# A change to a kernel

A Trainium2 kernel in raw Bass. Each change is traced through the code before it is run; then its result is given, and at the end why.

## The inputs

From the reference program:

~~~python
kernel_name = 'mk_adaln_attn_ffn_d1_seqx_r4_8f3e18'
~~~

The reference program's inputs, by name, type and shape:

~~~text
x: float32 [2, 1024, 256]
itok_Sx32_0_1023: int32 [1024, 32]
condB_uprev: float32 [2]
condB_tauraws: float32 [2]
cond_256: float32 [2, 64]
condB_bn2: float32 [2]
cond_1024: float32 [2, 256]
mask_SxS_bk0: bool [1024, 1024]
mask_Sx32_bk1: bool [1024, 32]
L0_cond_Wq: float32 [256, 256]
L0_cond_bq: float32 [256]
L0_cond_Wk: float32 [256, 256]
L0_cond_bk: float32 [256]
L0_cond_Wv: float32 [256, 256]
L0_cond_bv: float32 [256]
L0_cond_Wo: float32 [256, 256]
L0_cond_bo: float32 [256]
L0_attn_W_kqv: float32 [768, 256]
L0_attn_b_kqv: float32 [768]
L0_attn_W_proj: float32 [256, 256]
L0_attn_b_proj: float32 [256]
L0_cond2_tau_ctx: float32 []
L0_cond2_Wg: float32 [256, 512]
L0_cond2_bg: float32 [256]
L0_cond2_Wn1: float32 [64, 256]
L0_cond2_bn1: float32 [64]
L0_cond2_Wsoma: float32 [256, 256]
L0_cond2_bsoma: float32 [256]
L0_cond2_Wtemp: float32 [256, 256]
L0_cond2_btemp: float32 [256]
L0_cond2_Wout: float32 [256, 256]
L0_cond2_gamma: float32 [256]
L0_cond2_beta: float32 [256]
L0_ffn_router_w: float32 [8, 256]
L0_ffn_rg: float32 [8, 256, 1024]
L0_ffn_ru: float32 [8, 256, 1024]
L0_ffn_rd: float32 [8, 1024, 256]
L0_ffn_sg: float32 [256, 2048]
L0_ffn_su: float32 [256, 2048]
L0_ffn_sd: float32 [2048, 256]
~~~

## The kernel

This version passes the check below. Parts that the changes do not touch are left out, as marked.

~~~python
from contextlib import ExitStack
import concourse.bass as bass
from concourse import mybir
ALU = mybir.AluOpType
ACT = mybir.ActivationFunctionType
AX = mybir.AxisListType
F32 = mybir.dt.float32
BF16 = mybir.dt.bfloat16
U8 = mybir.dt.uint8
I32 = mybir.dt.int32
U32 = mybir.dt.uint32
P = 128
B, S, D, H = 2, 1024, 256, 16
DH = D // H
T = B * S
DC = D // P
NT = S // P
HALF = 512
NH = S // HALF
# ... lines 20 to 36 left out
HUGE = 1e30
HN = D // 4
ND = 2
E, TOPK = 8, 2
I_R, I_S = 4 * D, 8 * D
# ... lines 42 to 48 stand in the diff
STACK_LOADS = 7
PAUSE = ("pause",)
GAP = [PAUSE] * 8
POOL_UNITS = (0, 1, 3, 4, 5, 7)
PV_LAG = 4
# ... lines 54 to 65 left out
COLUMNS_S, COLUMNS_R = I_S // P, I_R // P
CHUNKS = T // HALF
TPC = HALF // P
# ... lines 69 to 77 left out
    def __init__(self, handle, keys, step=1):
        self.handle, self.step = handle, step
        self.value = {k: (i + 1) * step for i, k in enumerate(keys)}
        self.total = len(self.value) * step
    def after(self, key):
        return self.handle, self.value[key]
# ... lines 84 to 91 left out
    def tile(self, key):
        return self.tiles[self.turn[key][0]]
# ... lines 94 to 96 left out
    def emptied(self, key):
        i, n = self.turn[key]
        return self.empty[i], n + 1
# ... lines 100 to 106 left out
class Waits:
    def __init__(self, engine):
        self.engine, self.known = engine, {}
    def wait_ge(self, mark):
        handle, value = mark
        if value > self.known.get(id(handle), 0):
            self.known[id(handle)] = value
            self.engine.wait_ge(handle, value)
# ... lines 115 to 173 left out
def flat(units):
    return [v for u in units for v in (u if isinstance(u, list) else [u]) if v != PAUSE]
def mix_plan(b):
    plan = []
# ... lines 178 to 187 left out
def spread(items, lo, hi, cost):
    total = sum(cost(u) for u in items)
    at, out = 0.0, []
# ... lines 191 to 194 left out
def cut(items, share, cost):
    total, at, k = sum(cost(u) for u in items), 0.0, 0
# ... lines 197 to 210 left out
def max_stream(n):
# ... lines 212 to 215 left out
    mine, after = of_job(n + 1), of_job(n + 2)
    if n:
        mine = cut(mine, 1 - LEAD, max_cost)[1]
    after = cut(after, 1 - LEAD, max_cost)[0]
# ... lines 220 to 224 left out
def first_plan():
    products = sorted(projection(0, 0), key=lambda u: u[4])
    n = len(products) // 2
    plan = products[:n]
    for g in range(GROUPS):
        plan += [("count", g)] + products[n + g:n + g + 1]
    plan = with_splits(plan, SPLIT_FIRST)
    stored = plan.index(("third", *products[n - 1][1:]))
    plan = plan[:stored + 1] + [("stack", 0)] + plan[stored + 1:] + [("lam",)]
    rows = [(0, t, half) for half in range(NH) for t in range(NT)]
# ... lines 235 to 274 left out
def attention_plan():
    plan = []
# ... lines 277 to 279 left out
    for i in range(len(queue) + PV_LAG):
# ... lines 281 to 283 left out
        last = units_of(n)
# ... lines 285 to 312 left out
        while steps and (u >= last - 1 or steps[0][0] < ends[u]):
            now += flat([steps.pop(0)[1]])
# ... lines 315 to 330 left out
            elif kt == 0 and (m or half):
                plan.append(("o", m, 0) if half else ("o", m - 1, 1))
        while late and i >= late[0][0]:
            plan.append(late.pop(0)[1])
# ... lines 335 to 341 stand in the diff
        plan.append(("gu", "s", tc, i))
        if i:
            plan.append(("down", "s", tc, i - 1))
# ... lines 345 to 351 stand in the diff
    others += [outputs(1, 1)[k:k + NH] for k in (0, NH)] + mix_plan(1)
    plan = shared_plan(0, others) + shared_plan(1, others) + flat(others)
    plan += [("eload", 0), ("eload", 1)] + shared_plan(2, route_plan(1)) + [("fetch", 0)]
    for x in range(E):
        for i in range(COLUMNS_R):
            plan.append(("gu", "e", x, i))
            if i:
                plan.append(("down", "e", x, i - 1))
            if i == 3 and x + 1 < E:
                plan.append(("fetch", x + 1))
        plan.append(("down", "e", x, COLUMNS_R - 1))
        if x + 2 < E:
            plan.append(("eload", x + 2))
        plan.append(("eout", x))
# ... lines 366 to 382 stand in the diff
        def sem(name):
            return ctx.enter_context(nc.semaphore(name))
        def signal(name, keys, step=1):
            return Signal(sem(name), keys, step)
# ... lines 387 to 392 left out
        parts = dram("parts", [2, B, 2, PARTS, DH, H, S], BF16)
# ... lines 394 to 397 left out
        slots_in = dram("slots_in", [SLOTS, D], F32)
        slots_out = dram("slots_out", [SLOTS + 1, D], F32)
# ... lines 400 to 402 left out
        def of(*kinds):
            return [u for u in PLAN if u[0] in kinds]
        wide = [ctx.enter_context(nc.psum_tensor(f"wide{i}", [P, 2 * HALF], F32)) for i in range(3)]
        bank = [ctx.enter_context(nc.psum_tensor(f"bank{i}", [P, HALF], F32)) for i in range(2)]
# ... lines 407 to 420 left out
        BT = Psum(bank, [sem(f"tail_full{i}") for i in range(2)], [sem(f"tail_empty{i}") for i in range(2)], tail_uses())
        SC = Psum(wide[:2], [sem(f"wide_full{i}") for i in range(2)], [sem(f"wide_empty{i}") for i in range(2)],
                  score_uses())
        PV = Psum([pv_bank], [None], [sem("pv_empty")], [u[1:] for u in of("o")])
        ACC = Psum(wide[2:], [None], [sem("acc_empty")], [("acc", *u[1:3]) for u in of("down") if u[3] == 0])
# ... lines 426 to 429 left out
        F = dict(ident=cf[:, 0:P], iota_e=cf[:, P:P + E], slot_e=cf[:, P + E:P + 2 * E])
# ... lines 431 to 454 left out
        logit = carve(B * NT, E)
# ... lines 456 to 459 left out
        got = [w[:, c] for w in (w_soma, w_temp, w_g) for c in range(w.shape[1])]
# ... lines 461 to 533 left out
        COLS, ROWS_B = I_S // BLOCKS, COLUMNS_S // BLOCKS
        w_ffn = s2("ffn", [P, BLOCKS, 3, DC * COLS])
        wsg, wsu = ([w_ffn[:, k, z].rearrange("p (c m) -> p c m", c=DC) for k in BLOCK_AT] for z in range(2))
        wsd = [w_ffn[:, k, 2].rearrange("p (i n) -> p i n", n=D) for k in BLOCK_AT]
        sil = s2("sil", [P, 2, HALF])
        act_s = s2("act_s", [P, 3, HALF])
        best_f = s2("best_f", [P, B * NT, TOPK])
        lmax = s2("lmax", [P, B * NT])
        pick = s2("pick", [P, TOPK, B * NT, E])
        mask = s2("mask", [P, B * NT, E], BF16)
        before = s2("before", [P, B * NT + 1, E], BF16)
        far = s2("far", [P, B * NT, E])
        slot = s2("slot", [P, TOPK, B * NT])
        slot_w = s2("slot_w", [P, TOPK, B * NT], U32)
        slot_r = s2("slot_r", [P, TOPK, B * NT], U32)
        gain = s2("gain", [P, TOPK, B * NT])
        gsum = s2("gsum", [P, B * NT])
        xg = s2("xg", [P, 2, 3, D])
        xgT = s2("xgT", [P, 2, DC, CAP])
        e_out = s2("e_out", [P, 2, 3, D])
# ... lines 554 to 560 stand in the diff
        in_y1, in_hT = columns_of(y1), columns_of(hT[:, :, S:T])
        in_gate = [w_kqv[:].rearrange("p c m -> p (c m)")[:, 0:S], tabs.bitcast(F32)]
        MIX = [dict(ctx=in_y1, gate=in_gate, gated=in_gate, tr=[in_y1, in_gate], soma=in_hT, mod=in_hT, h1=in_gate[0][0:HN],
                    junk=[spare[:, k * D:(k + 1) * D] for k in range(2)]),
               dict(ctx=in_big[0], gated=in_big[1], tr=in_big[2:4], soma=in_big[4], gate=in_big[5], mod=in_big[6],
                    h1=big_at(14, 1)[0:HN], junk=[e_out[:, k, 0] for k in range(2)])]
        def w_slot(k):
            o = 3 * 2 * S * k
            g, u, dn = (big[:, o + j * 2 * S:o + (j + 1) * 2 * S] for j in range(3))
            return (g.rearrange("p (c m) -> p c m", c=DC), u.rearrange("p (c m) -> p c m", c=DC),
                    dn.rearrange("p (i n) -> p i n", i=I_R // P))
# ... lines 572 to 578 left out
        PRODUCTS = {ab: [u for u in of("product") if u[1:3] == ab] for ab in ((0, 0), (0, 1), (1, 0), (1, 1))}
        SET = {u[1:]: i % (SETS if ab != (0, 0) else SETS_FIRST) for ab, us in PRODUCTS.items() for i, u in enumerate(us)}
# ... lines 581 to 614 left out
        cut_d = signal("dve_cut", range(B))
# ... lines 616 to 625 left out
        prep_d = signal("dve_prep", ["add", "alpha", "bmax", "sub0", "sub1", "sum", "inv", "bw0", "bw1"])
        ln_d = signal("dve_ln", [(u, k) for u in of("stat", "ln", "hnorm", "rms")
                                 for k in dict(stat=range(2), ln=range(1), hnorm=["inv"] * (u[-1] == 0) + [*range(TPC), "gain", "shift"],
                                               rms=range(2))[u[0]]])
        stat_a = signal("act_stat", [k for u in of("ln", "square", "rms")
                                     for k in ([(*u, t) for t in range(NT)] if u[0] == "square" else [u])])
        route_d = signal("dve_route", ["zero"] + [(b, k) for b in range(B) for k in (
            "lmax", "minus", "top", "best", "best_f", "sum", "inv", "gain0", "gain1", "pick0", "pick1",
            "mask", *range(NT), "far", "map", "mul0", "slot0", "w0", "r0", "mul1", "slot1", "w1", "r1")])
# ... lines 635 to 641 stand in the diff
        eo_done = [signal(f"store_expert{k}", [(x, j) for x in range(k, E, 2) for j in range(2)], 16) for k in range(2)]
        n_got = len(got)
# ... lines 644 to 650 stand in the diff
        for u in ATT:
            if u[0] == "score":
                prob_at[u[1:]] = len(prob_use)
                prob_use.append(("pv", u[1], *place(*u[1:])[0:2]))
        def heads_of(ap):
# ... lines 656 to 672 left out
        OUTS = {(att, b): [u for u in of("resid" if att else "y") if u[1] == b] for att in range(2) for b in range(B)}
# ... lines 674 to 676 left out
        NORMED = {(b, g): (("hnorm", b, g), "shift") for b in range(B) for g in range(NT // TPC)}
        IN_JUNK = {u: i for i, u in enumerate([u for u in of("max") if JOBS[u[1]][0] == 0])}
        JUNKED = list(IN_JUNK)
        COUNTED = ("count", GROUPS - 1)
        def parts_stored(att, b, mcs=range(DC)):
            last = {SET[u[1:]]: u for u in PRODUCTS[att, b] if u[4] in mcs}
            return [parts_done[k].after((*u[1:], PARTS - 1)) for k, u in last.items()]
        def unit_ready(n, u):
            if on_diagonal(n, *place(n, u)[0:2]):
# ... lines 686 to 692 stand in the diff
        GU = {u: i for i, u in enumerate(GUS)}
        GUS_S = [u for u in GUS if u[1] == "s"]
        SHARED = {u: i for i, u in enumerate(GUS_S)}
        ph2.close()
        block = ctx.enter_context(nc.Block())
        @block.sync
        def _(e):
            w = Waits(e)
            def fetch_in(name, dst, src):
                e.dma_start(dst, src).then_inc(load[name].handle, 16)
# ... lines 703 to 712 left out
            def load_block(k):
                for dst, name in ((wsg, "sg"), (wsu, "su")):
                    e.dma_start(dst[k], chunks(A[name])[:, :, k * COLS:(k + 1) * COLS]).then_inc(ffn_in[k].handle, 16)
                e.dma_start(wsd[k], chunks(A["sd"])[:, k * ROWS_B:(k + 1) * ROWS_B]).then_inc(ffn_in[k].handle, 16)
            def division(u):
                kind = u[0]
                if kind == "num":
# ... lines 720 to 731 left out
                    for rows, src in heads:
                        e.dma_start(den[rows], src[DH].rearrange("(a t) -> a t", a=DH)).then_inc(den_in.handle, 16)
                    for rows, src in heads:
                        e.dma_start(o_norm[rows, c], src[0:DH]).then_inc(num_in[c].handle, 16)
# ... lines 736 to 744 left out
            for u in ATT:
                kind = u[0]
                if kind == "third":
                    _, att, b, qk, mc, h = u
                    k = SET[u[1:]]
                    for part, buf in enumerate(SPLIT[att, b][k][1:]):
                        w.wait_ge((BK.emptied(("product", *u[1:])), split_a.after(("middle", *u[1:])),
                                   split_p.after(u))[part])
                        dst = parts[att, b, qk, part, :, mc * H // DC:(mc + 1) * H // DC, h * HALF:(h + 1) * HALF]
                        e.dma_start(dst.rearrange("d h t -> h d t"), buf).then_inc(parts_done[k].handle, 16)
                elif kind == "stack":
# ... lines 756 to 758 left out
                    for mark in parts_stored(att, b, [q * DC // NQ]):
                        w.wait_ge(mark)
# ... lines 761 to 789 left out
                elif kind == "zero":
# ... lines 791 to 794 left out
                    if u[1] == 0:
                        e.dma_start(slots_out[SLOTS:SLOTS + 1, :], zeros[0:1, 0:D]).then_inc(zero_done.handle, 16)
                elif kind == "kb_load":
                    _, b, t = u
                    for mark in parts_stored(0, 1):
                        w.wait_ge(mark)
# ... lines 801 to 805 left out
                elif kind == "kw_load":
                    _, b, t, half = u
                    cols = slice(half * HALF, (half + 1) * HALF)
                    for mark in parts_stored(0, 0):
                        w.wait_ge(mark)
# ... lines 811 to 856 left out
            for mark in attention_done:
                w.wait_ge(mark)
            for k in range(EARLY, BLOCKS):
                load_block(k)
            for u in TAIL:
                kind = u[0]
                if kind == "eload":
                    x = u[1]
                    if x < 2:
                        for mark in mixer_done:
                            w.wait_ge(mark)
                    else:
                        w.wait_ge(down_done("e", x - 2, COLUMNS_R - 1))
                    for dst, name in zip(expert_w[x % 2], ("rg", "ru", "rd")):
                        e.dma_start(dst, chunks(A[name][x])).then_inc(expert_in[x % 2].handle, 16)
                elif kind in ("num", "inv"):
                    division(u)
                elif kind == "fetch":
                    x = u[1]
                    for b in range(B):
                        w.wait_ge(sent[b].end)
                    if x >= 2:
                        w.wait_ge(BT.filled(("xT", x - 2, DC - 1)))
                    rows = slots_in[x * CAP:(x + 1) * CAP, :]
                    e.dma_start(xg[:, x % 2, 0:2], rows[0:2 * P, :].rearrange("(t p) n -> p t n", p=P)
                                ).then_inc(xg_in[x % 2].handle, 16)
                    e.dma_start(xg[0:CAP - 2 * P, x % 2, 2], rows[2 * P:CAP, :]).then_inc(xg_in[x % 2].handle, 16)
                elif kind == "eout":
                    x = u[1]
                    w.wait_ge(ACC.emptied(("acc", "e", x)))
                    rows = slots_out[x * CAP:(x + 1) * CAP, :]
# ... lines 888 to 897 stand in the diff
            w = Waits(e)
            e.memset(v_aug[:, :, :, DH:DH + 1], 1.0).then_inc(const_done.handle, 1)
            w.wait_ge(const_done.after("ones"))
            e.memset(rowmax[:], -3e38).then_inc(const_done.handle, 1)
            w.wait_ge(const_done.end)
            w.wait_ge(load["small"].end)
            for att in range(2):
                if att:
                    w.wait_ge(scaled.after("b0"))
                e.tensor_scalar(bcol[:, 2 * att], bcol[:, 2 * att], SCALE, None, ALU.mult).then_inc(scaled.handle, 1)
            def times(u):
                w.wait_ge(num_in[u[3]].after((*u[1:], 2 * QUAD - 1)))
                w.wait_ge(inv_in.after((*u[1:], 2 * QUAD - 1)))
                e.tensor_tensor(o_norm[:, u[3]], o_norm[:, u[3]], inv_b, ALU.mult).then_inc(times_p.handle, 1)
            for u in ATT:
# ... lines 913 to 920 left out
                elif u[0] == "kw_sum" and u[1] == 0:
# ... lines 922 to 925 left out
                    e.tensor_tensor(o, o, listed_w[t % 2], ALU.add).then_inc(weight_p.handle, 1)
# ... lines 927 to 929 left out
                elif u[0] == "times":
                    times(u)
                elif u[0] == "score" and to_pool(*u[1:]):
# ... lines 933 to 935 left out
                    e.tensor_tensor(p, p, weight_of(*u[1:]), ALU.mult).then_inc(weigh_p.handle, 1)
                elif u[0] == "score" and u[1:] in capped_p.value:
                    first = first_of(u[1], *place(*u[1:])[0:2])
                    p = prob_tile(u[1:])[:, :, first:first + P]
# ... lines 940 to 947 stand in the diff
                    w.wait_ge(route_d.after((b, "w1")))
                    w.wait_ge(ln_d.after(NORMED[b, 1]))
                    w.wait_ge(zero_done.end)
                    for t in range(b * NT, (b + 1) * NT):
                        for k in range(TOPK):
                            e.indirect_dma_start(
                                out=slots_in, out_offset=bass.IndirectOffsetOnAxis(ap=slot_w[:, k, t:t + 1], axis=0),
                                in_=h_tok[:, t], in_offset=None, bounds_check=SLOTS - 1,
                                oob_is_err=False).then_inc(sent[b].handle, 16)
                elif u[0] == "gather":
                    t = u[1]
                    for k in range(TOPK):
                        g = got_of[t, k]
                        if t == 0 and k == 0:
                            for mark in [eo.end for eo in eo_done] + [route_d.after((B - 1, "r1")), zero_done.end] + mixer_done:
                                w.wait_ge(mark)
                        if t >= AHEAD:
                            w.wait_ge(comb_d.after((t - AHEAD, k)))
                        e.indirect_dma_start(
                            out=got[g], out_offset=None, in_=slots_out,
# ... lines 968 to 970 left out
        def _(e):
# ... lines 972 to 988 left out
            def mix(u):
# ... lines 990 to 998 left out
                if kind == "n1":
                    if b:
                        w.wait_ge(ring(TOKS[b * NT - 1]).filled(TOKS[b * NT - 1]))
                    else:
                        w.wait_ge(BK.filled(V[1, 1][-1]))
                        w.wait_ge(BK.filled(PRODUCTS[1, 1][-1]))
                        for mark in parts_stored(1, 1):
                            w.wait_ge(mark)
# ... lines 1007 to 1021 left out
                elif kind == "tok":
                    w.wait_ge(ring(u).filled(u))
                    e.activation(h_tok[:, u[2]], ring(u).tile(u)[:, 0:D], ACT.Copy).then_inc(ring(u).empty_sem(u), 1)
# ... lines 1025 to 1045 left out
            for u in ATT:
                kind = u[0]
                if kind == "product":
# ... lines 1049 to 1061 left out
                    elif (att, b) == (1, 1):
                        for mark in parts_stored(1, 0):
                            w.wait_ge(mark)
# ... lines 1065 to 1103 left out
                elif kind == "kw":
# ... lines 1105 to 1116 left out
                    if b == 0:
                        for mark in parts_stored(0, 0):
                            w.wait_ge(mark)
# ... lines 1120 to 1128 left out
                elif kind == "score":
# ... lines 1130 to 1136 left out
                    for mark in prob_vacant(u[1:]):
                        w.wait_ge(mark)
# ... lines 1139 to 1165 left out
            for mark in attention_done:
                w.wait_ge(mark)
            for u in TAIL:
# ... lines 1169 to 1171 left out
                elif kind == "soft":
                    lg = logit[:, u[1] * NT:(u[1] + 1) * NT]
                    w.wait_ge(route_d.after((u[1], "minus")))
                    e.activation(lg, lg, ACT.Exp).then_inc(route_a.handle, 1)
                elif kind == "gu":
                    n = HALF if u[1] == "s" else CAP
                    w.wait_ge(SC.filled(u))
                    i = GU[u]
# ... lines 1180 to 1187 stand in the diff
                    for t in range(TPC):
                        i = e.activation(y[:, tc * TPC + t], acc[:, t * D:(t + 1) * D], ACT.Copy)
                    i.then_inc(ACC.empty_sem(("acc", "s", tc)), 1)
                elif kind == "fetch":
                    x = u[1]
                    for c in range(DC):
                        w.wait_ge(BT.filled(("xT", x, c)))
                        if x >= 2:
                            w.wait_ge(SC.filled(("gu", "e", x - 2, COLUMNS_R - 1)))
                        e.activation(xgT[:, x % 2, c], BT.tile(("xT", x, c))[:, 0:CAP],
                                     ACT.Copy).then_inc(BT.empty_sem(("xT", x, c)), 1)
        @block.vector
        def _(e):
# ... lines 1201 to 1206 left out
            e.tensor_scalar(wrap, key, 0.0, float(S), ALU.is_lt, ALU.mult).then_inc(si, 1)
            w.wait_ge(index_d.after("neg"))
            e.tensor_tensor(key, key, wrap, ALU.add).then_inc(si, 1)
# ... lines 1210 to 1213 left out
            for n in range(2, NT):
                w.wait_ge(index_d.after(n - 1))
                e.scalar_tensor_tensor(out=key_hi, in0=key, scalar=float(n * P), in1=key_hi, op0=ALU.is_ge,
                                       op1=ALU.add).then_inc(si, 1)
            w.wait_ge(index_d.after(NT - 1))
            e.scalar_tensor_tensor(out=key_lo, in0=key_hi, scalar=-float(P), in1=key, op0=ALU.mult,
                                   op1=ALU.add).then_inc(si, 1)
            e.tensor_copy(listed, msk_u).then_inc(si, 1)
            w.wait_ge(index_d.after("listed"))
            e.tensor_scalar(listed, listed, -float(NT), float(NT), ALU.mult, ALU.add).then_inc(si, 1)
            w.wait_ge(index_d.after("far"))
            e.tensor_tensor(key_hi, key_hi, listed, ALU.add).then_inc(si, 1)
# ... lines 1226 to 1231 left out
            e.tensor_scalar(fl[2], fl[1], LAMBDA_MAX, None, ALU.mult).then_inc(sf, 1)
# ... lines 1233 to 1235 left out
            e.tensor_scalar(fl[4], fl[3], -1.0, 1.0, ALU.mult, ALU.add).then_inc(sf, 1)
            w.wait_ge(flag_d.after("dense"))
            e.tensor_scalar(fl[5], fl[3], NEG, None, ALU.mult).then_inc(sf, 1)
# ... lines 1239 to 1241 left out
            for b in range(B):
                e.tensor_scalar(cut[:, b], C["ident"], fl[5][:, b:b + 1], None, ALU.mult).then_inc(cut_d.handle, 1)
            sl, sr = ln_d.handle, route_d.handle
            def emptied(*u):
                return ring(u).emptied(u)
            def mix(u):
                kind = u[0]
                if kind == "mixprep":
                    w.wait_ge(gate_a.after("exp_tau"))
                    sx = prep_d.handle
                    e.tensor_scalar(ex[:, 0:3], ex[:, 0:3], 1.0, None, ALU.add).then_inc(sx, 1)
                    w.wait_ge(prep_d.after("add"))
# ... lines 1254 to 1260 left out
                    e.tensor_tensor(bsum[:, 0:DC], bw[:, 0:DC], bw[:, DC:2 * DC], ALU.add).then_inc(sx, 1)
# ... lines 1262 to 1264 left out
                    for d in range(ND):
                        e.tensor_tensor(bw[:, d * DC:(d + 1) * DC], bw[:, d * DC:(d + 1) * DC], bmax[:, 0:DC],
                                        ALU.mult).then_inc(sx, 1)
                elif kind == "ctx":
# ... lines 1269 to 1277 left out
                    e.tensor_tensor_scan(MIX[b]["ctx"][c], alpha[:, 0:1].broadcast_to([P, S]),
                                         xT[:, c, b * S:(b + 1) * S], 0.0, ALU.mult, ALU.add).then_inc(mix_d.handle, 1)
                elif kind == "gated":
# ... lines 1281 to 1283 left out
                    e.tensor_tensor(MIX[b]["gated"][mc], xT[:, mc, b * S:(b + 1) * S], MIX[b]["gate"][mc],
                                    ALU.mult).then_inc(mix_d.handle, 1)
                elif kind == "mul":
# ... lines 1287 to 1291 left out
                    e.scalar_tensor_tensor(out=MIX[b]["tr"][d][c], in0=MIX[b]["mod"][d], scalar=0.5, in1=MIX[b]["gated"][c],
                                           op0=ALU.add, op1=ALU.mult).then_inc(mix_d.handle, 1)
                elif kind == "scan":
# ... lines 1295 to 1297 left out
                    e.tensor_tensor_scan(tr, alpha[:, 1 + d:2 + d].broadcast_to([P, S]), tr, 0.0, ALU.mult,
                                         ALU.add).then_inc(mix_d.handle, 1)
                elif kind == "blend":
# ... lines 1301 to 1304 left out
                    e.tensor_scalar(tr, tr, bw[:, c:c + 1], None, ALU.mult).then_inc(mix_d.handle, 1)
                elif kind == "temporal":
# ... lines 1307 to 1310 left out
                    e.scalar_tensor_tensor(out=tr0, in0=tr1, scalar=bw[:, DC + c:DC + c + 1], in1=tr0,
                                           op0=ALU.mult, op1=ALU.add).then_inc(mix_d.handle, 1)
                elif kind == "inner":
# ... lines 1314 to 1317 left out
                    e.tensor_tensor(MIX[b]["soma"][mc], MIX[b]["soma"][mc], MIX[b]["gate"][mc], ALU.mult).then_inc(mix_d.handle, 1)
# ... lines 1319 to 1364 left out
            for u in ATT:
# ... lines 1366 to 1392 left out
                elif kind == "max":
# ... lines 1394 to 1396 left out
                    acc = rowmax[:, n % 2, h, qt, half:half + 1]
# ... lines 1398 to 1411 left out
                elif kind == "fin" and u[2] % 2 == 0:
# ... lines 1413 to 1416 left out
                    if k == 0:
                        for mark in [BK.emptied(v) for v in MAXES[n][-2:]]:
                            w.wait_ge(mark)
# ... lines 1420 to 1435 left out
                elif kind == "kb":
# ... lines 1437 to 1443 left out
                    e.tensor_scalar(bias[:, t, :], tab[:, t % 2, :] if b else count_row[TURNS.index(t) % ROW_BUFS], 0.0, fl[5][:, b:b + 1],
                                    ALU.is_equal, ALU.mult).then_inc(bias_d.handle, 1)
                elif kind == "kw_sum" and u[1]:
# ... lines 1447 to 1450 left out
                    e.scalar_tensor_tensor(out=o, in0=listed_w[t % 2],
                                           scalar=fl[3][:, b:b + 1], in1=o, op0=ALU.mult,
                                           op1=ALU.add).then_inc(weight_d.handle, 1)
                elif kind == "weigh":
                    _, n, v = u
                    p = prob_tile((n, v))
                    key_ = ("score", n, v)
                    w.wait_ge(exp_a.after(key_))
                    w.wait_ge(weight_ready(n, v))
                    for mark in prob_vacant((n, v)):
                        w.wait_ge(mark)
                    e.scalar_tensor_tensor(out=p, in0=heads_of(SC.tile(key_)[:]), scalar=HUGE, in1=weight_of(n, v),
                                           op0=ALU.min, op1=ALU.mult).then_inc(SC.empty_sem(key_), 1)
                elif kind in MIX_KINDS:
                    mix(u)
            for mark in attention_done:
                w.wait_ge(mark)
            e.memset(before[:, 0, :], 0.0).then_inc(sr, 1)
            for u in TAIL:
# ... lines 1470 to 1472 left out
                elif kind == "logit":
# ... lines 1474 to 1476 left out
                    w.wait_ge(BT.filled(u))
                    w.wait_ge(ln_d.after((("rms", b), 1)))
                    e.tensor_tensor(lg, BT.tile(u)[:, 0:NT * E].rearrange("p (t x) -> p t x", t=NT),
                                    rms[:, ts].unsqueeze(2).broadcast_to([P, NT, E]),
                                    ALU.mult).then_inc(BT.empty_sem(u), 1)
                    w.wait_ge(BT.emptied(u))
# ... lines 1483 to 1486 left out
                elif kind == "pick":
# ... lines 1488 to 1490 left out
                    w.wait_ge(route_a.after(("soft", b)))
# ... lines 1492 to 1499 left out
                    e.tensor_copy(best_f[:, ts], best[:, ts, 0:TOPK]).then_inc(sr, 1)
                    e.tensor_reduce(gsum[:, ts], top8[:, ts, 0:TOPK], AX.X, ALU.add).then_inc(sr, 1)
# ... lines 1502 to 1504 left out
                    for k in range(TOPK):
                        e.tensor_tensor(gain[:, k, ts], top8[:, ts, k], gsum[:, ts], ALU.mult).then_inc(sr, 1)
# ... lines 1507 to 1510 left out
                    e.tensor_tensor(mask[:, ts], pick[:, 0, ts], pick[:, 1, ts], ALU.add).then_inc(sr, 1)
                    w.wait_ge(route_d.after((b, "mask")))
                    for k, t in enumerate(tiles):
                        if k:
                            w.wait_ge(route_d.after((b, k - 1)))
                        e.tensor_tensor(before[:, t + 1], before[:, t], mask[:, t], ALU.add).then_inc(sr, 1)
                elif kind == "slots":
                    b = u[1]
                    ts = slice(b * NT, (b + 1) * NT)
                    pos = BT.tile(("pos", b))[:, 0:NT * E].rearrange("p (t x) -> p t x", t=NT)
                    w.wait_ge(BT.filled(("pos", b)))
                    e.tensor_scalar(far[:, ts], pos, float(CAP), FAR, ALU.is_ge, ALU.mult).then_inc(sr, 1)
                    e.tensor_tensor(slot_map[:, ts], pos, F["slot_e"].unsqueeze(1).broadcast_to([P, NT, E]),
                                    ALU.add).then_inc(BT.empty_sem(("pos", b)), 1)
                    w.wait_ge(route_d.after((b, "far")))
                    w.wait_ge(BT.emptied(("pos", b)))
                    e.tensor_tensor(slot_map[:, ts], slot_map[:, ts], far[:, ts], ALU.add).then_inc(sr, 1)
                    w.wait_ge(route_d.after((b, "map")))
                    for k in range(TOPK):
                        e.tensor_tensor(pick[:, k, ts], pick[:, k, ts], slot_map[:, ts], ALU.mult).then_inc(sr, 1)
                        w.wait_ge(route_d.after((b, f"mul{k}")))
                        e.tensor_reduce(slot[:, k, ts], pick[:, k, ts], AX.X, ALU.add).then_inc(sr, 1)
# ... lines 1533 to 1535 left out
                elif kind == "gu":
                    _, of_, x, i = u
                    n = HALF if of_ == "s" else CAP
                    j = GU[u]
                    gu = SC.tile(u)
                    if of_ == "s":
                        dst = act_s[:, SHARED[u] % 3]
# ... lines 1543 to 1549 stand in the diff
                            for mark in mixer_done:
                                w.wait_ge(mark)
                    w.wait_ge(silu_a.after(u))
                    e.tensor_tensor(dst, sil[:, j % 2, 0:n], gu[:, HALF:HALF + n], ALU.mult).then_inc(SC.empty_sem(u), 1)
                elif kind == "eout":
                    x = u[1]
                    acc = ACC.tile(("acc", "e", x))
                    w.wait_ge(acc_done.after(("e", x)))
                    if x >= 2:
                        w.wait_ge(eo_done[x % 2].after((x - 2, 1)))
                    else:
                        for mark in mixer_done:
                            w.wait_ge(mark)
                    e.tensor_copy(e_out[:, x % 2, 0:2], acc[:, 0:2 * D].rearrange("p (t n) -> p t n", t=2))
                    e.tensor_copy(e_out[0:CAP - 2 * P, x % 2, 2], acc[0:CAP - 2 * P, 2 * D:3 * D]
# ... lines 1565 to 1578 stand in the diff
            def output(u):
                _, b, mc, half = u
                att = int(u[0] == "resid")
                w.wait_ge(load["wproj" if att else "wo"].end)
                for c in range(DC):
# ... lines 1584 to 1589 left out
            def product(u, K, wt, src, rows=P):
                h = u[-1]
                w.wait_ge(ring(u).vacant(u))
                for k in range(K):
                    i = e.matmul(ring(u).tile(u)[0:rows], wt(k), src(k)[:, h * HALF:(h + 1) * HALF], start=(k == 0),
# ... lines 1595 to 1634 left out
            for u in ATT:
# ... lines 1636 to 1666 left out
                elif kind == "count":
                    g = u[1]
                    acc = SC.tile(u)
# ... lines 1670 to 1725 left out
                elif kind == "pv":
# ... lines 1727 to 1732 left out
                    for pair in range(PAIRS_OF):
                        v = unit_at(n, half, kt, pair)
                        w.wait_ge(unit_ready(n, v))
                        for j in range(PAIRS_OF):
                            g = PAIRS_OF * pair + j
                            i = e.matmul(pv_bank[g * HB:g * HB + DH + 1, first:HALF], v_aug[:, kt, q * QUAD + g, :],
                                         prob_tile((n, v))[:, j, first:HALF], start=kt == 0, stop=kt == last_kt(n, half),
                                         skip_group_check=True)
# ... lines 1741 to 1745 left out
            for u in TAIL:
                kind = u[0]
                if kind != "gu":
                    for mark in attention_done:
                        w.wait_ge(mark)
# ... lines 1751 to 1754 left out
                elif kind == "logit":
# ... lines 1756 to 1758 left out
                    w.wait_ge(BT.vacant(u))
# ... lines 1760 to 1763 left out
                    i.then_inc(BT.full_sem(u), 1)
                elif kind == "pos":
# ... lines 1766 to 1768 left out
                    w.wait_ge(BT.vacant(u))
# ... lines 1770 to 1772 left out
                    i.then_inc(BT.full_sem(u), 1)
                elif kind == "gu":
# ... lines 1775 to 1785 left out
                    else:
                        w.wait_ge(expert_in[x % 2].after((x, 2)))
                        for c in range(DC):
                            w.wait_ge(BT.emptied(("xT", x, c)))
# ... lines 1790 to 1798 left out
                elif kind == "down":
                    _, of_, x, i = u
                    acc = ACC.tile(("acc", of_, x))
                    if i == 0:
                        w.wait_ge(ACC.vacant(("acc", of_, x)))
# ... lines 1804 to 1817 stand in the diff
                elif kind == "resT":
                    tc = u[1]
                    acc = ACC.tile(("acc", "s", tc))
                    for t in range(TPC):
# ... lines 1822 to 1838 stand in the diff
    f = np.zeros((P, CF_W), np.float32)
    f[:, :P] = np.eye(P)
    for par in range(2):
        for g in range(QUAD):
            for d in range(DH):
# ... lines 1844 to 1848 left out
    f[:, a + E:a + 2 * E] = np.arange(E) * CAP
# ... lines 1850 to 1854 left out
def layout(inputs):
# ... lines 1856 to 1858 left out
    a["xT"] = i["x"].reshape(T, D).T
# ... lines 1860 to 1905 left out
~~~

## The check

Each version is built for the chip and then run in the instruction-level simulator with its race detector on. The run must end, and the outputs must be finite and agree with the reference within bounds. A version can fail by a data race, a semaphore race, a deadlock, NaN or inf, wrong values, a read of memory that it has not written, or a refusal by the build. The simulator fills memory that was never written with NaN and refuses most reads of bytes that still belong to an earlier tile.

## Change 1, to the kernel above

~~~diff
--- before.py
+++ after.py
@@ -42,7 +42,8 @@
 CAP = max(int(1.25 * T / E), 1)
 SLOTS = E * CAP
 ZEROED = 5
-TILES = [(0, P), (P, P), (2 * P, CAP - 2 * P)]
+TILES = 3
+ROOM = TILES * P
 PAIRS_OF = QUAD // 2
 LEAD = 0.6
 FIN_STEPS = 6
@@ -335,7 +336,7 @@
     plan.append(("o", len(JOBS) - 1, 1))
     return first_plan() + with_splits(flat(plan), SPLIT_AT)
 def route_plan(b):
-    return [("logit", b), ("soft", b), ("pick", b), ("pos", b), ("slots", b), ("send", b)]
+    return [("logit", b), ("soft", b), ("pick", b)] + [PAUSE] * (4 * b) + [("pos", b), ("slots", b), ("send", b)]
 def shared_plan(tc, others):
     plan = []
     for i in range(COLUMNS_S):
@@ -345,7 +346,7 @@
         for _ in range(STEPS_PER_COLUMN):
             if others:
                 plan += flat([others.pop(0)])
-    return plan + [("down", "s", tc, COLUMNS_S - 1), ("resT", tc)]
+    return plan + [("resT", tc), ("down", "s", tc, COLUMNS_S - 1)]
 def tail_plan():
     last, route = (1, 1, NQ // 2 - 1), route_plan(0)
     others = [("num", *last), *route[:3], ("inv", *last), *route[3:5], ("times", *last), *route[5:], PAUSE]
@@ -366,17 +367,11 @@
     tiles = [(t, k) for t in range(B * NT) for k in range(TOPK)]
     last = B * NT - TPC
     plan += [("gather", t) for t in range(AHEAD)]
-    others = [None] * 6
-    for t in range(last):
-        others += [("combine", t, t + AHEAD)]
-    mine = []
-    for f in shared_plan(CHUNKS - 1, others):
-        if f is None:
-            continue
-        mine += [("combine", f[1]), ("gather", f[2])] if f[0] == "combine" else [f]
-    for f in others:
-        mine += [("combine", f[1]), ("gather", f[2])]
-    return plan + mine + [("combine", t) for t in range(last, B * NT)]
+    others = [PAUSE] * 4
+    for t in range(B * NT):
+        others += [[("combine", t), ("gather", t + AHEAD)] if t + AHEAD < B * NT else ("combine", t)]
+    plan += shared_plan(CHUNKS - 1, others) + flat(others)
+    return plan + [("total", t) for t in range(last, B * NT, 2)]
 AHEAD = 4
 def build(nc, A, out):
     with ExitStack() as ctx:
@@ -554,7 +549,7 @@
         big = s2("big", [P, 15 * S])
         def big_at(k, n):
             return big[:, k * S:(k + n) * S]
-        act_e = big_at(12, 3)[:, 0:I_R // P * CAP].rearrange("p (i n) -> p i n", n=CAP)
+        act_e = big_at(12, 3)[:, 0:I_R // P * ROOM].rearrange("p (i n) -> p i n", n=ROOM)
         def columns_of(ap):
             return [ap[:, c] for c in range(ap.shape[1])]
         in_big = [columns_of(big_at(2 * k, 2).rearrange("p (c t) -> p c t", c=DC)) for k in range(7)]
@@ -635,7 +630,7 @@
         route_a = signal("act_route", of("soft"))
         sent = [signal(f"tokens_sent{b}", range(NT * TOPK), 16) for b in range(B)]
         silu_a = signal("act_silu", of("gu"))
-        down_done_p = signal("pe_down", [u for u in of("down") if u[1] == "s" or u[3] < COLUMNS_R - 1])
+        down_done_p = signal("pe_down", [u for u in of("down") if u[3] < (COLUMNS_S if u[1] == "s" else COLUMNS_R) - 1])
         acc_done = signal("pe_acc", [u[1:3] for u in of("down") if u[3] == 0])
         expert_in = [signal(f"load_expert{k}", [(x, j) for x in range(k, E, 2) for j in range(3)], 16) for k in range(2)]
         xg_in = [signal(f"load_tokens{k}", [(x, j) for x in range(k, E, 2) for j in range(2)], 16) for k in range(2)]
@@ -644,7 +639,10 @@
         got_of = {(u[1], k): (u[1] * TOPK + k) % n_got for u in of("gather") for k in range(TOPK)}
         got_in = [signal(f"gather{g}", [tk for tk in got_of if got_of[tk] == g], 16) for g in range(n_got)]
         comb_d = signal("dve_comb", [(u[1], k) for u in of("combine") for k in range(TOPK)])
-        done = signal("store_out", range(B * NT), 16)
+        total_d = signal("dve_total", of("total"))
+        padded = signal("pool_pad", ["rows", "columns"])
+        OUT_TILES = [u[1] for u in of("combine") if u[1] < B * NT - TPC] + [u[1] + k for u in of("total") for k in range(2)]
+        done = signal("store_out", OUT_TILES, 16)
         V = {ab: [u for u in of("v") if u[1:3] == ab] for ab in ((0, 0), (0, 1), (1, 0), (1, 1))}
         LAST_PV = {n: [u for u in of("pv") if u[1] == n][-1] for n in range(len(JOBS))}
         prob_use, prob_at = [], {}
@@ -686,7 +684,8 @@
                 return capped_p.after((n, u))
             return weigh_p.after((n, u)) if to_pool(n, u) else SC.emptied(("score", n, u))
         def down_done(kind, x, i):
-            return acc_done.after((kind, x)) if kind == "e" and i == COLUMNS_R - 1 else down_done_p.after(("down", kind, x, i))
+            final = (COLUMNS_S if kind == "s" else COLUMNS_R) - 1
+            return acc_done.after((kind, x)) if i == final else down_done_p.after(("down", kind, x, i))
         attention_done = [BK.emptied(u) for u in banked[-BANKS:]] + [PV.emptied((len(JOBS) - 1, NH - 1))]
         mixer_done = [ring(TOKS[-1]).filled(TOKS[-1]), mix_d.end, stat_a.after(("square", B - 1, NT - 1))]
         GUS = of("gu")
@@ -888,10 +887,14 @@
                     e.dma_start(rows[0:2 * P, :].rearrange("(t p) n -> p t n", p=P), e_out[:, x % 2, 0:2]
                                 ).then_inc(eo_done[x % 2].handle, 16)
                     e.dma_start(rows[2 * P:CAP, :], e_out[0:CAP - 2 * P, x % 2, 2]).then_inc(eo_done[x % 2].handle, 16)
-                elif kind == "combine":
+                elif kind == "combine" and u[1] in OUT_TILES[0:-TPC]:
                     t = u[1]
                     w.wait_ge(comb_d.after((t, TOPK - 1)))
                     e.dma_start(out[t * P:(t + 1) * P, :], y[:, t]).then_inc(done.handle, 16)
+                elif kind == "total":
+                    w.wait_ge(total_d.after(u))
+                    for t in range(u[1], u[1] + 2):
+                        e.dma_start(out[t * P:(t + 1) * P, :], y[:, t]).then_inc(done.handle, 16)
             w.wait_ge(done.end)
         @block.gpsimd
         def _(e):
@@ -940,8 +943,16 @@
                     w.wait_ge(SC.emptied(u))
                     e.affine_select(p, p, [[0, PAIRS_OF], [1, P]], ALU.is_ge, 0.0, base=0,
                                     channel_multiplier=-1).then_inc(capped_p.handle, 1)
+            for mark in attention_done:
+                w.wait_ge(mark)
+            e.memset(xg[CAP - 2 * P:P, :, TILES - 1], 0.0).then_inc(padded.handle, 1)
+            w.wait_ge(padded.after("rows"))
             for u in TAIL:
-                if u[0] == "times":
+                if u == ("eload", 0):
+                    for mark in mixer_done:
+                        w.wait_ge(mark)
+                    e.memset(act_e[:, :, CAP:ROOM], 0.0).then_inc(padded.handle, 1)
+                elif u[0] == "times":
                     times(u)
                 elif u[0] == "send":
                     b = u[1]
@@ -1180,8 +1191,8 @@
                     if i >= 2:
                         w.wait_ge(SC.emptied(GUS[i - 2]))
                     e.activation(sil[:, i % 2, 0:n], SC.tile(u)[:, 0:n], ACT.Silu).then_inc(silu_a.handle, 1)
-                elif kind == "resT":
-                    tc = u[1]
+                elif kind == "down" and u[1] == "s" and u[3] == COLUMNS_S - 1 and u[2] + 1 < CHUNKS:
+                    tc = u[2]
                     acc = ACC.tile(("acc", "s", tc))
                     w.wait_ge(acc_done.after(("s", tc)))
                     w.wait_ge(sent[tc * HALF // S].end)
@@ -1543,7 +1554,7 @@
                         if SHARED[u] >= 3:
                             w.wait_ge(down_done(*GUS_S[SHARED[u] - 3][1:]))
                     else:
-                        dst = act_e[:, i]
+                        dst = act_e[:, i, 0:CAP]
                         if x:
                             w.wait_ge(down_done("e", x - 1, COLUMNS_R - 1))
                         else:
@@ -1565,14 +1576,28 @@
                                   ).then_inc(ACC.empty_sem(("acc", "e", x)), 1)
                 elif kind == "combine":
                     t = u[1]
-                    w.wait_ge(ACC.emptied(("acc", "s", t // TPC)))
+                    last = t >= B * NT - TPC
+                    if last:
+                        w.wait_ge(sent[B - 1].end)
+                    else:
+                        w.wait_ge(ACC.emptied(("acc", "s", t // TPC)))
                     for k in range(TOPK):
                         g = got_of[t, k]
                         w.wait_ge(got_in[g].after((t, k)))
                         if k:
                             w.wait_ge(comb_d.after((t, k - 1)))
-                        e.scalar_tensor_tensor(out=y[:, t], in0=got[g], scalar=gain[:, k, t:t + 1], in1=y[:, t],
-                                               op0=ALU.mult, op1=ALU.add).then_inc(comb_d.handle, 1)
+                        if last and not k:
+                            e.tensor_scalar(y[:, t], got[g], gain[:, k, t:t + 1], None, ALU.mult).then_inc(comb_d.handle, 1)
+                        else:
+                            e.scalar_tensor_tensor(out=y[:, t], in0=got[g], scalar=gain[:, k, t:t + 1], in1=y[:, t],
+                                                   op0=ALU.mult, op1=ALU.add).then_inc(comb_d.handle, 1)
+                elif kind == "total":
+                    t, k = u[1], u[1] % TPC
+                    acc = ACC.tile(("acc", "s", CHUNKS - 1))
+                    w.wait_ge(comb_d.after((t + 1, TOPK - 1)))
+                    w.wait_ge(acc_done.after(("s", CHUNKS - 1)))
+                    e.tensor_tensor(y[:, t:t + 2], acc[:, k * D:(k + 2) * D].rearrange("p (t n) -> p t n", t=2),
+                                    y[:, t:t + 2], ALU.add).then_inc(total_d.handle, 1)
         @block.tensor
         def _(e):
             w = Waits(e)
@@ -1804,14 +1829,16 @@
                     w.wait_ge(SC.emptied(("gu", of_, x, i)))
                     if of_ == "s":
                         a = act_s[:, SHARED["gu", "s", x, i] % 3]
+                        final = i == COLUMNS_S - 1
                         for t in range(TPC):
                             m = e.matmul(acc[:, t * D:(t + 1) * D], a[:, t * P:(t + 1) * P], wsd[i // ROWS_B][:, i % ROWS_B],
-                                         start=(i == 0 and t % 2 == 0), stop=False, skip_group_check=True)
-                        m.then_inc(down_done_p.handle, 1)
+                                         start=(i == 0 and t % 2 == 0), stop=final, skip_group_check=True)
+                        m.then_inc((acc_done if final else down_done_p).handle, 1)
                     else:
                         wd_ = expert_w[x % 2][2]
-                        for t, (o, n) in enumerate(TILES):
-                            m = e.matmul(acc[0:n, t * D:(t + 1) * D], act_e[:, i, o:o + n], wd_[:, i],
+                        w.wait_ge(padded.end)
+                        for t in range(TILES):
+                            m = e.matmul(acc[:, t * D:(t + 1) * D], act_e[:, i, t * P:(t + 1) * P], wd_[:, i],
                                          start=(i == 0 and t % 2 == 0), stop=(i == COLUMNS_R - 1),
                                          skip_group_check=True)
                         m.then_inc((acc_done if i == COLUMNS_R - 1 else down_done_p).handle, 1)
@@ -1822,17 +1849,16 @@
                         for c in range(DC):
                             m = e.matmul(acc[:, t * D + c * P:t * D + (c + 1) * P],
                                          xT[:, c, tc * HALF + t * P:tc * HALF + (t + 1) * P], F["ident"], start=False,
-                                         stop=True, skip_group_check=True)
-                    m.then_inc(acc_done.handle, 1)
+                                         stop=False, skip_group_check=True)
                 elif kind == "fetch":
                     x = u[1]
                     w.wait_ge(xg_in[x % 2].after((x, 1)))
+                    w.wait_ge(padded.after("rows"))
                     for c in range(DC):
                         key_ = ("xT", x, c)
                         w.wait_ge(BT.vacant(key_))
-                        for t, (o, n) in enumerate(TILES):
-                            m = e.transpose(BT.tile(key_)[:, o:o + n], xg[0:n, x % 2, t, c * P:(c + 1) * P],
-                                            F["ident"][0:n, 0:n])
+                        for t in range(TILES):
+                            m = e.transpose(BT.tile(key_)[:, t * P:(t + 1) * P], xg[:, x % 2, t, c * P:(c + 1) * P], F["ident"])
                         m.then_inc(BT.full_sem(key_), 1)
 def constants():
     import numpy as np
~~~

### Trace

**Step 1. Inventory, in diff order.**
- `TILES` becomes 3. `ROOM` = 384, with `CAP` = int(1.25·2048/8) = 320.
- `route_plan(1)` gains four PAUSEs before `pos`.
- `shared_plan` puts `resT` before the last `down`.
- The tail plan has combines 0..15 with gathers 4..15 inside chunk 3, then `total` 12 and 14.
- `act_e` is viewed as 8 × 384.
- `down_done_p` loses the last shared column. `total_d`, `padded` and `OUT_TILES` are new, and `done` is keyed by tile.
- `down_done` sends the last column of both kinds to `acc_done`.
- SP has a `total` store branch.
- Pool waits on `attention_done`, memsets xg rows, then memsets the `act_e` columns at `eload 0`.
- ACT copies the accumulator at the last shared `down`, except for chunk 3.
- DVE has a narrower `dst`, new combine forms and `total`.
- PE uses full 128-wide tiles for down and transposes. `acc_done` moves from `resT` to the last `down`.

**Step 2. Does the padded `act_e` fit?** `I_R // P` = 1024/128 = 8, and 8·384 = 3072 = 3·S. `big_at(12, 3)` is exactly 3072 columns, ending at 15·S, the end of `big`. The expert slots cover 0..6S and 6S..12S, so neither overlaps. No growth.

**Step 3. Who writes the pads before PE reads them?** For i = 0 the pad is 320..383, for i = 4 it is 1856..1919, and for i = 7 it is 3008..3071. Pool writes them with `e.memset(act_e[:, :, CAP:ROOM], 0.0)`. DVE writes `act_e[:, i, 0:CAP]`, which is disjoint. PE's tile t = 2 reads columns 256..383, 64 real and 64 zero, after `w.wait_ge(padded.end)`, value 2. The first pads lie in `in_big[6]`, the `mod` buffer of batch 1. Could the memset strike it while it is being read? The `mul` readers increment `mix_d`, and the Pool branch waits on `mixer_done`, which holds `mix_d.end`. `h1` of batch 1 is rows 0..63 of offsets 2048..3071, so it meets the pads of i = 5, 6 and 7; its PE readers come before the last `tok`, which `mixer_done` also holds.

**Step 4. The `padded` semaphore.** Rows takes it to 1. Pool then waits on `padded.after("rows")` before anything else, and columns takes it to 2. Value 1 can only mean rows. PE's fetch waits for 1 and its down for 2. Neither wait can be met by the wrong increment.

**Step 5. The xg pad.** `xg[64:128, :, 2]` has shape [64, 2, 256], starting at partition 64, for both slots. The fetch DMA writes `xg[0:64, x % 2, 2]`, disjoint partitions, so one memset serves all eight experts. PE transposes t = 2 into BT columns 256..383, inside a 512-column bank, and ACT copies only `0:CAP`. Operands are 128 × 128 with the full identity.
Is the address free that early? Formerly the first xg write came after `sent[b].end`. Now the gate is `attention_done`, the one used by DVE before its memset of `before` and by SP before `load_block`. The lines that allocate the first-phase buffers are left out, so it is not printed whether another live buffer underlies xg. The printed aliases of the batch 1 mixer use `big` and `e_out`, not xg.

**Step 6. Can Pool block itself?** Its tail order is `times`, `send 0`, `eload 0`, `send 1`, gathers. `mixer_done` comes from the units of `mix_plan(1)`, all placed before `eload 0` by `flat(others)`. Their outputs need `times`, issued earlier on Pool. `attention_done` needs only ATT work. No cycle.

**Step 7. Route plan.** `route_plan(0)` has no PAUSE, so the slices `[:3]`, `[3:5]`, `[5:]` hold. `route_plan(1)` has 10 entries. `shared_plan(2, ...)` has 16 columns, so with at least one step per column all are used, and `send 1` precedes the final down of chunk 2, where ACT waits on `sent[1].end`. The constant's own line is left out. `tail_uses`, which orders the BT bank, is also unseen.

**Step 8. PE order at a shared chunk's end.** The trips are down 0 (start on t = 0 and t = 2, one per bank), down 1..14, resT, down 15. `resT` has `start=False` after down 0..14 wrote all its columns, so it adds. PE matmuls complete in program order, as the Trainium skill states for TensorE, so the `acc_done` increment on the last matmul of down 15 covers resT. `acc_done` keys are s0, s1, s2, e0..e7, s3, the order of the final downs. Each non-final down increments `down_done_p` once, matching its keys.

**Step 9. Reuse of `act_s`.** DVE at ("s", 1, 2) has SHARED 18 and waits for entry 15, `("s", 0, 15)`, now `acc_done.after(("s", 0))`. PE issues that down before gu ("s", 1, 0), so nothing circles. ACT copies s0 before its gu of chunk 1, so `ACC.vacant` for down ("s", 1, 0) is met.

**Step 10. Expert accumulators.** Three tiles use columns 0..767. Tiles 0 and 1 are in the first bank and tile 2 in the second, with starts at t = 0 and t = 2. `e_out` takes only rows 0:64 of tile 2, so the extra zero rows are unused.

**Step 11. Who empties ACC for s3?** Nobody now. Combine asks for `ACC.emptied` only when t < 12, and no later use needs `vacant`. The printed lines hold no other waiter.

**Step 12. Gathers and combines.** `others` holds 4 PAUSEs and 16 entries. t = 0 gives combine 0 then gather 4, t = 11 gives combine 11 then gather 15, and t = 12..15 give a combine alone. `shared_plan` pops first and `flat(others)` takes the rest, so none is lost. Gather t waits on `comb_d.after((t - AHEAD, k))`, and that combine stands earlier. No gather waits on chunk 3's PE work, so DVE waiting for gathered rows cannot lock chunk 3.

**Step 13. y tiles 12..15.** They used to be seeded by ACT from PSUM. Now DVE with k = 0 writes `got * gain`, and k = 1 adds after `comb_d.after((t, 0))`. Could the earlier write hit something still read? The ACT seed carried `sent[...].end` and `acc_done`. The DVE write keeps `sent[B - 1].end`, and its gathers follow all `eo_done` ends and `mixer_done`. Of what the seed waited for, only chunk 3's shared work stays open. Its printed SBUF operands include `act_s`, `sil`, the weights, the identity and `xT`; y's allocation is left out.

**Step 14. `total`.** t = 12 gives k = 0 and columns 0..511. t = 14 gives k = 2 and columns 512..1023. Each is one bank viewed as [P, 2, 256], one PSUM input beside an SBUF one, which VectorE allows. It waits on `comb_d.after((t + 1, 1))`, covering both tiles, and on `acc_done.after(("s", 3))`, so PE has left both banks. Chunk 3's sum and residual are added exactly once.

**Step 15. Stores.** `OUT_TILES` is 0..11 then 12, 13, 14, 15. `[0:-TPC]` is 0..11, stored after `comb_d`. Each `total` stores two tiles after `total_d`. Sixteen stores of 16 make 256 = `done.end`.

**Step 16. Weighing.** No printed line gives a fault. The riskiest new access is the early xg memset, gated by `attention_done`. Next is the `act_e` pad memset over the mixer's buffer, closed by `mixer_done` on Pool and `padded.end` on PE. What remains is unseen aliasing under xg and y. The forecast is that the version passes.

Verdict before the run: it passes the check (chance of passing: 85 in 100).

### Result

The version passed the check. It also gave the right result on a Trainium2 chip.

## Why change 1 passed

A near version failed with a data race:

~~~text
RaceCondition: Serialization hazard (Pool instruction with Q7 core 0 writing SBUF partitions 64-79 then Pool instruction with Q7 core 4 writing SBUF partitions 64-79): the earlier instruction is Pool instruction #418 and engine Pool is only synchronized with Pool instructions through #417 when the current instruction issues; two Q7 cores both reading, or both writing, the same 16 SBUF partitions at the same time can corrupt data and hang the Pool engine (seen on trn2 hardware). Make the Pool engine wait for the earlier instruction's completion before it issues the current one.
Earlier instruction:
[cut]
~~~

From that version to this one:

~~~diff
--- before.py
+++ after.py
@@ -947,4 +947,5 @@
                 w.wait_ge(mark)
             e.memset(xg[CAP - 2 * P:P, :, TILES - 1], 0.0).then_inc(padded.handle, 1)
+            w.wait_ge(padded.after("rows"))
             for u in TAIL:
                 if u == ("eload", 0):
~~~

The place most likely to break is the first added Pool memset, `e.memset(xg[CAP - 2 * P:P, :, TILES - 1], 0.0)`. `CAP` is 320, so its operand starts at partition 64. The Q7 cores are counted from the operand's start partition, so core 0 writes partitions 64-79. In a Pool instruction whose operand starts at partition 0, those partitions belong to core 4.

The next such compute instruction on Pool is likely the `tensor_tensor` in `times`, which writes `o_norm`; the printed part of the message does not name it. The addresses differ, but two cores write the same 16 partitions. The waits in `times` name `num_in` and `inv_in`, and neither covers the memset.

`w.wait_ge(padded.after("rows"))` does. `padded` has the keys `["rows", "columns"]`, so value 1 can only be the memset's own increment.

The near version differs by that line alone. Its message reports exactly this pair of cores on 64-79, with Pool synchronized only through #417 when the earlier instruction is #418. The rule on two cores sharing 16 partitions comes from the message. The Trainium skill's GPSIMD engine reference adds that consecutive Pool instructions are no barrier between Q7 cores, and describes a stale read. The version with the wait gave the right result on a chip; the near version there is not run.

The trace in hindsight. The forecast was right. Step 4 holds the deciding line, "Pool then waits on `padded.after("rows")` before anything else", but uses it only to show that the semaphore's values are unambiguous. Steps 5 and 16 weigh the early xg memset by its address and `attention_done`, never by which core serves partitions 64-79, so the real risk was passed over rather than closed. Steps 5 and 13 left open what shares memory with xg and y, since those lines are left out; the simulator pass shows no such conflict in its run. Step 7 left `STEPS_PER_COLUMN` and `tail_uses` unseen; the pass shows that this order neither deadlocked nor gave wrong values there.

To carry over. When a change adds a GpSimd compute instruction whose operand starts at a partition other than 0, work out which Q7 core serves each 16 partitions in it and in the neighbouring Pool instructions.
